# A change to a kernel

A Trainium2 kernel in Tile for eight cores. Each change is traced through the code before it is run; then its result is given, and at the end why.

## The inputs

From the reference program:

~~~python
kernel_name = 'mk_macaron_d1_jaxref_r4_628b62'
_drawn_inputs = setup_float32
def setup_float32(seed: int=0):
    np.random.seed(seed)
    _w = jnp.asarray
    def _L0_attn_setup():
        import jax, jax.numpy as jnp
        import numpy as np
        N_HEAD = 16
        EPS = 1e-05
        ROPE_BASE = 10000.0
        key = jax.random.key(0)
        ks = jax.random.split(key, 6)
        B, T, C = (2, 512, 256)
        s = 0.02
        return {'x': jax.random.normal(ks[0], (B, T, C), dtype=jnp.float32), 'wq': jax.random.normal(ks[1], (C, C), dtype=jnp.float32) * s, 'wk': jax.random.normal(ks[2], (C, C), dtype=jnp.float32) * s, 'wv': jax.random.normal(ks[3], (C, C), dtype=jnp.float32) * s, 'wproj': jax.random.normal(ks[4], (C, C), dtype=jnp.float32) * s, 'g_rms': jnp.ones((C // N_HEAD,), dtype=jnp.float32)}
    _L0_attn_in = _L0_attn_setup()
    def _L0_ffn_setup():
        import jax, jax.numpy as jnp
        import numpy as np
        D_MODEL = 256
        EXPERT_DIM = 1024
        N_EXPERTS = 8
        CAP_FACTOR = 0.5
        key = jax.random.key(0)
        ks = jax.random.split(key, 7)
        inp = {'input': jax.random.normal(ks[0], (4, 1024, D_MODEL), dtype=jnp.float32), 'w_switch': jax.random.normal(ks[1], (D_MODEL, N_EXPERTS), dtype=jnp.float32) * 0.02, 'b_switch': jnp.zeros((N_EXPERTS,), jnp.float32), 'w1': jax.random.normal(ks[2], (N_EXPERTS, D_MODEL, EXPERT_DIM), dtype=jnp.float32) * 0.02, 'b1': jnp.zeros((N_EXPERTS, EXPERT_DIM), jnp.float32), 'w2': jax.random.normal(ks[3], (N_EXPERTS, EXPERT_DIM, D_MODEL), dtype=jnp.float32) * 0.02, 'b2': jnp.zeros((N_EXPERTS, D_MODEL), jnp.float32)}
        return inp
    _L0_ffn_in = _L0_ffn_setup()
    _d = {'L0_attn_x': _L0_attn_in['x'], 'L0_attn_wq': _L0_attn_in['wq'], 'L0_attn_wk': _L0_attn_in['wk'], 'L0_attn_wv': _L0_attn_in['wv'], 'L0_attn_wproj': _L0_attn_in['wproj'], 'L0_attn_g_rms': _L0_attn_in['g_rms'], 'L0_ffn_w_switch': _L0_ffn_in['w_switch'], 'L0_ffn_b_switch': _L0_ffn_in['b_switch'], 'L0_ffn_w1': _L0_ffn_in['w1'], 'L0_ffn_b1': _L0_ffn_in['b1'], 'L0_ffn_w2': _L0_ffn_in['w2'], 'L0_ffn_b2': _L0_ffn_in['b2']}
    _x0 = _d['L0_attn_x']
    _d['L0_attn_x'] = jax.random.normal(jax.random.fold_in(jax.random.key(0), 1), (8, 1024, 256), dtype=_x0.dtype)
    del _x0
    return _d
def setup_float32(seed=0):
    import zlib
    import numpy as np
    out = dict(_drawn_inputs(seed))
    spreads = {'L0_attn_g_rms': (1.0, 0.6),
     'L0_ffn_b_switch': (0.0, 0.1),
     'L0_ffn_b1': (0.0, 0.1),
     'L0_ffn_b2': (0.0, 0.1)}
    factors = {'L0_attn_wq': 4.119, 'L0_attn_wk': 4.151, 'L0_attn_wv': 2.873}
    for name, (base, spread) in spreads.items():
        noise = np.random.default_rng([zlib.crc32(name.encode()), seed]).standard_normal(out[name].shape)
        drawn = base * np.exp(spread * noise) if base else spread * noise
        out[name] = jnp.asarray(drawn.astype(out[name].dtype))
    for name, factor in factors.items():
        out[name] = (out[name] * factor).astype(out[name].dtype)
    return out
def setup_inputs():
    return {k: jnp.asarray(v).astype(jnp.bfloat16) for k, v in setup_float32(0).items()}
~~~

## The kernel

This version passes the check below.

~~~python
import numpy as np
import ml_dtypes
import concourse.tile as tile
import concourse.bass as bass
from concourse.libnrt import CoreAddress, logical_to_physical_core_id
from concourse.replica_groups import get_dma_mask_from_physical
from concourse import mybir
BF = mybir.dt.bfloat16
F32 = mybir.dt.float32
F16 = mybir.dt.float16
I32 = mybir.dt.int32
ACT = mybir.ActivationFunctionType
OP = mybir.AluOpType
AX = mybir.AxisListType
ET = mybir.EngineType
CH = 512
TOK = 1024
CAP = 512
EPS = 1e-5
def input_shard_spec():
    return {"L0_attn_x": (("core_a", "core_b", "hbm"), None, None)}
def _rope_tables():
    inv = (1.0 / 10000.0 ** (np.arange(0, 16, 2, dtype=np.float32) / np.float32(16))).astype(np.float32)
    fr = np.outer(np.arange(1024, dtype=np.float32), inv).astype(np.float32)
    def rb(a):
        u = a.astype(np.float32).view(np.uint32)
        u = ((u + 0x7FFF + ((u >> 16) & 1)) & 0xFFFF0000).astype(np.uint32)
        return u.view(np.float32)
    c, s = rb(np.cos(fr)), rb(np.sin(fr))
    cos = np.zeros((16, 1024), np.float32)
    sin = np.zeros((16, 1024), np.float32)
    for d in range(16):
        cos[d] = c[:, d % 8]
        sin[d] = s[:, d % 8] if d < 8 else -s[:, d % 8]
    return cos, sin
def kernel(tc, ins, outs):
    nc = tc.nc
    x_d = ins["L0_attn_x"]
    out_d = outs[0]
    p = np.arange(128)
    ident = np.eye(128, dtype=np.float32)
    tri = (p[:, None] < p[None, :]).astype(np.float32)
    blk16 = ((p[:, None] // 16) == (p[None, :] // 16)).astype(np.float32) / 16.0
    gsel = (p[:, None] == (p[None, :] % 16)).astype(np.float32)
    gswp = (p[:, None] == ((p[None, :] + 8) % 16)).astype(np.float32)
    bfc = np.concatenate([ident, tri, np.ones((128, 128), np.float32), blk16, gsel, gswp], axis=1)
    misc = np.zeros((128, 32), np.float32)
    for j in range(8):
        misc[:, 16 + j] = p + 128 * j
    misc[:, 4] = (p // 16) % 2 == 0
    misc[:, 5] = (p // 16) % 2 == 1
    misc[:, 8:16] = np.arange(8)[None, :]
    f32c = np.concatenate([ident, misc], axis=1)
    cos16, sin16 = _rope_tables()
    pidm = (np.arange(8)[None, :] < np.arange(8)[:, None]).astype(np.float32)
    t_bfc = nc.inline_tensor(bfc.astype(ml_dtypes.bfloat16), name="c_bf")
    t_f32 = nc.inline_tensor(f32c, name="c_f32")
    t_rope = nc.inline_tensor(np.tile(np.concatenate([cos16, sin16], axis=1), (8, 1)).astype(ml_dtypes.bfloat16), name="c_rope")
    t_pid = nc.inline_tensor(pidm, name="c_pid")
    from contextlib import ExitStack
    with ExitStack() as ctx:
        cp = ctx.enter_context(tc.tile_pool(name="const", bufs=1))
        wp = ctx.enter_context(tc.tile_pool(name="work", bufs=1))
        rp = ctx.enter_context(tc.tile_pool(name="rot", bufs=2))
        psum = {}
        def psum_pool(name, banks):
            if psum:
                psum["stack"].close()
            psum["stack"] = ExitStack()
            psum["pool"] = psum["stack"].enter_context(tc.tile_pool(name=name, bufs=1, space=bass.MemoryType.PSUM))
            psum["banks"] = banks
        psum_pool("psum_head", 8)
        def sbig():
            return psum["pool"].tile([128, 2, 512], F32, tag="s", bufs=2, name="s")
        def fps(dtype=F32, shape=(128, 512)):
            return psum["pool"].tile(list(shape), dtype, tag="f", bufs=psum["banks"], name="f")
        def ops():
            return psum["pool"].tile([128, 512], F32, tag="o", bufs=1, name="o")
        def xps(ex):
            return fps()[:]
        x_sb = cp.tile([128, 8, 256], BF, name="x_sb")
        cbf = cp.tile([128, 768], BF, name="cbf")
        for hf in range(2):
            nc.sync.dma_start(out=x_sb[:, 4 * hf:4 * hf + 4], in_=x_d[0, 512 * hf:512 * hf + 512].rearrange("(b p) d -> p b d", p=128))
            if hf == 0:
                nc.sync.dma_start(out=cbf[:], in_=t_bfc[:])
        wsw = cp.tile([128, 2, 8], BF, name="wsw")
        nc.sync.dma_start(out=wsw[:], in_=ins["L0_ffn_w_switch"][:].rearrange("(k p) e -> p k e", p=128))
        cf = cp.tile([128, 160], F32, name="cf")
        nc.sync.dma_start(out=cf[:], in_=t_f32[:])
        bsw = cp.tile([128, 8], F32, name="bsw")
        nc.gpsimd.dma_start(out=bsw[:], in_=ins["L0_ffn_b_switch"][:].partition_broadcast(128))
        nc.scalar.preload_act_table_set("natural_log_exp_and_others")
        b2p = cp.tile([128, 256], BF, name="b2p")
        nc.gpsimd.memset(b2p[:], 0.0)
        nc.scalar.dma_start(out=b2p[0:8], in_=ins["L0_ffn_b2"][:, :])
        gz = cp.tile([128, 1], BF, name="gz")
        nc.gpsimd.memset(gz[:], 0.0)
        nc.scalar.dma_start(out=gz[0:16, :], in_=ins["L0_attn_g_rms"][:].rearrange("(d o) -> d o", o=1))
        fp = ctx.enter_context(tc.tile_pool(name="ffn", bufs=1))
        attention = ExitStack()
        ap = attention.enter_context(tc.tile_pool(name="att", bufs=1))
        qk = ap.tile([128, 2, 1024], BF, name="qk")
        km = [ap.tile([128, 2, 1024], BF, name=f"km{i}") for i in range(2)]
        va = ap.tile([128, 8, 16, 32], BF, name="va")
        early = ExitStack()
        ep = early.enter_context(tc.tile_pool(name="early", bufs=1))
        b1s = ep.tile([128, 1024], BF, name="b1s")
        nc.gpsimd.memset(b1s[:], 0.0)
        nc.scalar.dma_start(out=b1s[0:8], in_=ins["L0_ffn_b1"][:, :])
        w1 = cp.tile([128, 8, 2, 1024], BF, name="w1")
        w2 = cp.tile([128, 8, 8, 256], BF, name="w2")
        wnat = ep.tile([128, 4, 2, 256], BF, name="wnat")
        rope = cp.tile([128, 2048], BF, name="rope")
        for e in range(8):
            nc.sync.dma_start(out=w1[:, e], in_=ins["L0_ffn_w1"][e].rearrange("(k p) h -> p k h", p=128))
            nc.sync.dma_start(out=w2[:, e], in_=ins["L0_ffn_w2"][e].rearrange("(p m) d -> p m d", m=8))
            if e == 0:
                for i, nm in enumerate(("wq", "wk", "wv", "wproj")):
                    nc.sync.dma_start(out=wnat[:, i], in_=ins["L0_attn_" + nm][:].rearrange("(b p) c -> p b c", p=128))
                nc.sync.dma_start(out=rope[:], in_=t_rope[:])
        pid = nc.gpsimd.partition_id()
        pmask = cp.tile([1, 8], F32, name="pmask")
        nc.gpsimd.dma_start(out=pmask[:], in_=t_pid[bass.ds(pid, 1), :])
        identb, trib, onesb, blkb, gselb, gswpb = (cbf[:, i * 128:(i + 1) * 128] for i in range(6))
        identf = cf[:, 0:128]
        pcol = [cf[:, 144 + j:145 + j] for j in range(8)]
        par = [cf[:, 132 + j:133 + j] for j in range(2)]
        iota8 = cf[:, 136:144]
        epsc = cp.tile([128, 1], F32, name="epsc")
        nc.vector.memset(epsc[:], EPS)
        ones_w = cp.tile([128, 8], BF, name="ones_w")
        nc.vector.memset(ones_w[:], 1.0)
        onesh = cp.tile([128, 128], F16, name="onesh")
        nc.vector.memset(onesh[:], 1.0)
        ones1f = cp.tile([1, 128], F32, name="ones1f")
        nc.vector.memset(ones1f[:], 1.0)
        iotaT = cp.tile([128, CH], F16, name="iotaT")
        nc.gpsimd.iota(iotaT[:], [[1, CH]], base=0, channel_multiplier=0, allow_small_or_imprecise_dtypes=True)
        wswf = cp.tile([128, 2, 8], F32, name="wswf")
        nc.vector.tensor_copy(wswf[:], wsw[:])
        pc = fps()
        for k in range(2):
            nc.tensor.matmul(pc[:, 0:8], lhsT=onesb, rhs=wsw[:, k, :], start=(k == 0), stop=(k == 1))
        csw = cp.tile([128, 8], F32, name="csw")
        nc.vector.tensor_copy(csw[:], pc[:, 0:8])
        def drain(gen):
            while True:
                try:
                    next(gen)
                except StopIteration as stop:
                    return stop.value
        def sorted_buffers(pool):
            d = dict(pool=pool)
            d["xs"] = [pool.tile([128, 2, 2 * CH], BF, name=f"xsc{c}") for c in range(2)]
            d["ys"] = [pool.tile([128, 2, 2 * CH], BF, name=f"ysc{c}") for c in range(2)]
            d["ye"] = [pool.tile([128, 2, 2 * CH], BF, name=f"ye{i}") for i in range(2)]
            for t in d["ye"]:
                nc.gpsimd.memset(t[:], 0.0)
            for t in d["xs"]:
                nc.vector.memset(t[:, :, CH:2 * CH], 0.0)
            return d
        buf_a = sorted_buffers(ep)
        nc.gpsimd.memset(va[:], 1.0)
        xln = wp.tile([128, 8, 256], BF, name="xln")
        x1 = wp.tile([128, 8, 256], F32, name="x1")
        b1c = cp.tile([128, 8, 8], F32, name="b1c")
        b2c = cp.tile([128, 2, 8], F32, name="b2c")
        wT = cp.tile([128, 3, 2, 256], BF, name="wT")
        wS = cp.tile([128, 2, 2, 256], BF, name="wS")
        wpT = cp.tile([128, 4, 256], BF, name="wpT")
        gcol = cp.tile([128, 2], F32, name="gcol")
        def bias_prep(wq):
            pb = fps(dtype=BF, shape=(128, 1024))
            for m in range(8):
                nc.tensor.transpose(pb[:, m * 128:(m + 1) * 128], b1s[:].rearrange("p (c m) -> p m c", m=8)[:, m, :], identb)
            nc.vector.tensor_copy(b1c[:], pb[:].rearrange("p (m c) -> p m c", c=128)[:, :, 0:8])
            pb = fps(dtype=BF, shape=(128, 256))
            for k in range(2):
                nc.tensor.transpose(pb[:, k * 128:(k + 1) * 128], b2p[:, k * 128:(k + 1) * 128], identb)
            nc.vector.tensor_copy(b2c[:], pb[:].rearrange("p (k c) -> p k c", c=128)[:, :, 0:8])
        def weight_prep(wq):
            for i in range(3):
                for kc in range(2):
                    pt = fps(dtype=BF, shape=(128, 256))
                    for ob in range(2):
                        nc.tensor.transpose(pt[:, ob * 128:(ob + 1) * 128], wnat[:, i, ob, kc * 128:(kc + 1) * 128], identb)
                    nc.scalar.copy(wT[:, i, kc, :], pt[:, 0:256])
                    if i < 2:
                        v = wT[:, i, kc, :].rearrange("p (h t d) -> p h t d", t=2, d=8)
                        o = wS[:, i, kc, :].rearrange("p (h t d) -> p h t d", t=2, d=8)
                        nc.gpsimd.tensor_copy(o[:, :, 0, :], v[:, :, 1, :])
                        nc.gpsimd.tensor_copy(o[:, :, 1, :], v[:, :, 0, :])
            pg = fps()
            nc.tensor.matmul(pg[:, 0:1], lhsT=gselb, rhs=gz[:], start=True, stop=True)
            nc.tensor.matmul(pg[:, 1:2], lhsT=gswpb, rhs=gz[:], start=True, stop=True)
            nc.scalar.copy(gcol[:], pg[:, 0:2])
            nc.scalar.activation(rope[:, 0:1024], rope[:, 0:1024], ACT.Copy, scale=gcol[:, 0:1])
            nc.scalar.activation(rope[:, 1024:2048], rope[:, 1024:2048], ACT.Copy, scale=gcol[:, 1:2])
        wpp = ep.tile([128, 2, 4, 4, 32], BF, name="wpp")
        def spread_projection():
            nc.gpsimd.memset(wpp[:], 0.0)
            for ob in range(2):
                for a in range(2):
                    for b in range(2):
                        v = wnat[:, 3, ob, a * 128:(a + 1) * 128].rearrange("p (r b d) -> p r b d", b=2, d=16)
                        nc.gpsimd.tensor_copy(wpp[:, ob, a * 2 + b, :, 0:16], v[:, :, b, :])
        def projection_prep():
            for g in range(4):
                pt = fps(dtype=BF, shape=(128, 256))
                for ob in range(2):
                    nc.tensor.transpose(pt[:, ob * 128:(ob + 1) * 128], wpp[:, ob, g].rearrange("p r d -> p (r d)"), identb)
                nc.scalar.copy(wpT[:, g, :], pt[:, 0:256])
                yield
        def moments(src, nb):
            st = rp.tile([128, nb, 6], F32, tag="ln_st", name="ln_st", padded_shape=[128, 8, 6])
            mv = rp.tile([128, nb, 2], F32, tag="ln_mv", name="ln_mv", padded_shape=[128, 8, 2])
            for b in range(nb):
                nc.vector.bn_stats(st[:, b, :], src[:, b, :])
                if b % 2:
                    yield
            for b in range(nb):
                nc.vector.bn_aggr(mv[:, b, :], st[:, b, :])
            yield
            rstd = rp.tile([128, nb], F32, tag="ln_rstd", name="ln_rstd", padded_shape=[128, 8])
            lnv = rp.tile([128, nb], F32, tag="ln_lnv", name="ln_lnv", padded_shape=[128, 8])
            nc.scalar.activation(lnv[:], mv[:, :, 1], ACT.Ln, bias=epsc[:, 0:1])
            nc.scalar.activation(rstd[:], lnv[:], ACT.Exp, scale=-0.5)
            yield
            return mv, rstd
        def normal(src, nb, mv, rstd, out_bf, ex):
            if ex:
                nmr = rp.tile([128, nb], F32, tag="ln_nmr", name="ln_nmr", padded_shape=[128, 8])
                nc.vector.scalar_tensor_tensor(nmr[:], mv[:, :, 0], -1.0, rstd[:], op0=OP.mult, op1=OP.mult)
            for b in range(nb):
                if ex:
                    nc.scalar.activation(out_bf[:, b, :], src[:, b, :], ACT.Identity, bias=nmr[:, b:b + 1], scale=rstd[:, b:b + 1])
                else:
                    nc.vector.tensor_scalar(
                        out_bf[:, b, :], src[:, b, :], mv[:, b, 0:1], rstd[:, b:b + 1], op0=OP.subtract, op1=OP.mult)
            yield
        def products(src, c, exact_bf16, ex):
            dt = BF if exact_bf16 else F32
            pl = psum["pool"].tile([128, 32], F32, tag="f", bufs=psum["banks"], name="pl", padded_shape=[128, 512])
            w = wsw if exact_bf16 else wswf
            for h in range(0, 4, 2):
                xT = fp.tile([128, 512], dt, tag="xT", name="xT", bufs=2, padded_shape=[128, 1024 if exact_bf16 else 512])
                pt = fps(dtype=dt, shape=(128, 512))
                ptv = pt[:].rearrange("p (b k t) -> p b k t", b=2, k=2)
                for b in range(2):
                    for k in range(2):
                        nc.tensor.transpose(ptv[:, b, k, :], src[:, 4 * c + h + b, k * 128:(k + 1) * 128],
                                            identb if exact_bf16 else identf)
                (nc.scalar.copy if ex else nc.vector.tensor_copy)(xT[:], pt[:])
                yield
                for b in range(2):
                    for k in range(2):
                        nc.tensor.matmul(pl[:, (h + b) * 8:(h + b + 1) * 8], lhsT=xT[:, (2 * b + k) * 128:(2 * b + k + 1) * 128], rhs=w[:, k, :],
                                         start=(k == 0), stop=(k == 1))
            yield
            return pl
        def logits(src, c, pl, L, ex):
            nb, b0 = 4, 4 * c
            src, xl = src[:, b0:b0 + nb, :], xln[:, b0:b0 + nb, :]
            mv, rstd = yield from moments(src, nb)
            S = [128, nb, 8]
            def t8(nm, dtype=F32):
                return rp.tile(S, dtype, name=nm, bufs=2)
            l1 = t8("r_l1")
            nc.vector.tensor_tensor(l1[:], csw[:].unsqueeze(1).to_broadcast(S), mv[:, :, 0:1].to_broadcast(S), op=OP.mult)
            l2 = t8("r_l2")
            nc.vector.tensor_tensor(l2[:], pl[:].rearrange("p (b e) -> p b e", e=8), l1[:], op=OP.subtract)
            l3 = t8("r_l3")
            nc.vector.tensor_tensor(l3[:], l2[:], rstd[:].unsqueeze(2).to_broadcast(S), op=OP.mult)
            nc.vector.tensor_tensor(L[:, b0:b0 + nb, :], l3[:], bsw[:].unsqueeze(1).to_broadcast(S), op=OP.add)
            yield
            yield from normal(src, nb, mv, rstd, xl, ex)
        def both(src, c, exact_bf16, L, ex):
            pl = yield from products(src, c, exact_bf16, ex)
            yield from logits(src, c, pl, L, ex)
        def routing(tag):
            return dict(oh=wp.tile([128, 8, 8], BF, name="oh" + tag), slot=wp.tile([128, 8], F32, name="slot" + tag),
                        off=wp.tile([128, 2, 2, 8], F32, name="off" + tag), ti=wp.tile([1, 32], I32, name="ti" + tag),
                        tot=wp.tile([128, 8], F32, name="tot" + tag))
        def route(r, L, c):
            S = [128, 4, 8]
            L, oh, slot, off, ti = L[:, 4 * c:4 * c + 4, :], r["oh"][:, 4 * c:4 * c + 4, :], r["slot"][:, 4 * c:4 * c + 4], r["off"], r["ti"]
            def t8(nm, dtype=F32, shape=S):
                return rp.tile(shape, dtype, name=nm, bufs=2)
            mx = t8("r_mx", shape=[128, 4])
            nc.vector.tensor_reduce(mx[:], L, axis=AX.X, op=OP.max)
            lt = t8("r_lt")
            nc.vector.tensor_tensor(lt[:], L, mx[:].unsqueeze(2).to_broadcast(S), op=OP.is_lt)
            cand = t8("r_cand")
            nc.vector.scalar_tensor_tensor(cand[:], lt[:], 64.0, iota8.unsqueeze(1).to_broadcast(S), op0=OP.mult, op1=OP.add)
            best = t8("r_best", shape=[128, 4])
            nc.vector.tensor_reduce(best[:], cand[:], axis=AX.X, op=OP.min)
            nc.vector.tensor_tensor(oh, cand[:], best[:].unsqueeze(2).to_broadcast(S), op=OP.is_equal)
            below = t8("r_below", BF)
            nc.vector.tensor_tensor(below[:], iota8.unsqueeze(1).to_broadcast(S), best[:].unsqueeze(2).to_broadcast(S), op=OP.is_gt)
            yield
            pr = fps()
            prv = pr[:, 0:32].rearrange("p (b e) -> p b e", e=8)
            nc.tensor.matmul(prv, lhsT=trib, rhs=oh, start=True, stop=False)
            for k in range(1, 4):
                nc.tensor.matmul(prv[:, k:4, :], lhsT=onesb, rhs=oh[:, 0:4 - k, :], start=False, stop=False)
            for k in range(4):
                nc.tensor.matmul(prv, lhsT=onesb, rhs=below[:, k:k + 1, :].to_broadcast(S), start=False, stop=(k == 3))
            for i, v in enumerate((below[:], oh)):
                for k in range(4):
                    nc.tensor.matmul(pr[:, 32 + 8 * i:40 + 8 * i], lhsT=onesb, rhs=v[:, k, :], start=(k == 0), stop=(k == 3))
            yield
            s2 = t8("r_s2")
            nc.vector.tensor_tensor(s2[:], prv, oh, op=OP.mult)
            nc.vector.tensor_reduce(slot, s2[:], axis=AX.X, op=OP.add)
            nc.vector.tensor_copy(off[:, c], pr[:, 32:48].rearrange("p (i e) -> p i e", e=8))
            nc.vector.tensor_copy(ti[:, 8 + 8 * c:16 + 8 * c], off[0:1, c, 0, :])
            if c == 0:
                nc.vector.tensor_copy(ti[:, 24:32], off[0:1, 0, 1, :])
            else:
                nc.vector.tensor_tensor(r["tot"][:], off[:, 0, 1, :], off[:, 1, 1, :], op=OP.add)
                nc.vector.tensor_scalar(ti[:, 0:8], r["tot"][0:1, :], 1.0, float(CH), op0=OP.max, op1=OP.min)
            yield
        why = "counts of tokens, clamped to the chunk by the routing"
        def w1t(e, k, m):
            return w1[:, e, k, :].rearrange("p (c m) -> p m c", m=8)[:, m, :]
        def load_regs(ap, engines, lo, hi):
            return nc.values_load_multi_w_load_instructions(ap, engines=engines, min_val=lo, max_val=hi,
                                                            skip_runtime_bounds_check_because=why)[1]
        def counts(r):
            ti = r["ti"]
            wid = load_regs(ti[0:1, 0:8], (ET.DVE, ET.PE, ET.Activation), 1, CH)
            offs = [load_regs(ti[0:1, 8 + 8 * c:16 + 8 * c], (ET.DVE, ET.Pool), 0, CH) for c in range(2)]
            w0 = load_regs(ti[0:1, 24:32], (ET.DVE, ET.Pool), 0, CH)
            r["regs"] = wid, offs, w0
        def slot_diagonals(r, d, c):
            if c == 0:
                r["dg"] = d["pool"].tile([128, 8, 128], F16, name="dg", bufs=1)
            for b in range(4 * c, 4 * c + 4):
                nc.gpsimd.tensor_scalar(r["dg"][:, b, :], identf, r["slot"][:, b:b + 1], None, op0=OP.mult)
        def sort(r, d, c, ex):
            perm = d["pool"].tile([128, 4, CH], BF, tag="perm", name="perm", bufs=2)
            for b in range(4):
                nc.vector.tensor_scalar(perm[:, b, :], iotaT[:], r["slot"][:, 4 * c + b:4 * c + b + 1], None, op0=OP.is_equal)
                if b % 2:
                    yield
            for k in range(2):
                ps = fps()
                for b in range(4):
                    nc.tensor.matmul(ps[:], lhsT=xln[:, 4 * c + b, k * 128:(k + 1) * 128], rhs=perm[:, b, :],
                                     start=(b == 0), stop=(b == 3))
                (nc.scalar.copy if k and ex else nc.vector.tensor_copy)(d["xs"][c][:, k, 0:CH], ps[:])
                yield
        def experts(r, d):
            xs, yo, yeb, pool = d["xs"], d["ys"], d["ye"], d["pool"]
            wid, offs, w0 = r["regs"]
            ex = True
            sh = []
            def set_shapes(e):
                s_pe, s_v, s_a = nc.tensor.shape_register(e), nc.vector.shape_register(e), nc.scalar.shape_register(e)
                nc.tensor.move_shape([s_pe], [[(1, wid[e])]])
                nc.vector.move_shape([s_v], [[(1, wid[e])]])
                if ex:
                    nc.scalar.move_shape([s_a], [[(1, wid[e])]])
                sh.append((s_pe, s_v, s_a))
            xes, hTs = {}, {}
            def gather(e):
                xe = xes[e] = pool.tile([128, 2, 2 * CH], BF, tag="xe", name="xe", bufs=2)
                nc.vector.tensor_copy(xe[:, :, 0:CH], xs[0][:, :, bass.ds(offs[0][e], CH)])
                nc.vector.tensor_copy(xe[:, :, bass.ds(w0[e], CH)], xs[1][:, :, bass.ds(offs[1][e], CH)])
            def stage1(e):
                set_shapes(e)
                s_pe, s_v, s_a = sh[e]
                xe = xes[e]
                hT = hTs[e] = fp.tile([128, 8, CH], BF, tag="hT", name="hT", bufs=2)
                for m in range(8):
                    ph = xps(ex)
                    for k in range(2):
                        nc.tensor.matmul(ph[:, 0:CH].shape_from_register(s_pe), lhsT=w1t(e, k, m),
                                         rhs=xe[:, k, 0:CH].shape_from_register(s_pe), start=(k == 0), stop=(k == 1))
                    if ex and m != 6:
                        nc.scalar.activation(hT[:, m, :].shape_from_register(s_a), ph[:, 0:CH].shape_from_register(s_a),
                                             ACT.Relu, bias=b1c[:, m, e:e + 1])
                    else:
                        nc.vector.tensor_scalar(hT[:, m, :].shape_from_register(s_v), ph[:, 0:CH].shape_from_register(s_v),
                                                b1c[:, m, e:e + 1], 0.0, op0=OP.add, op1=OP.max)
                    if m % 4 == 3:
                        yield
            def stage2(e):
                s_pe, s_v, s_a = sh[e]
                hT = hTs.pop(e)
                ye = yeb[e % 2]
                for dblk in range(2):
                    py = xps(ex)
                    for m in range(8):
                        nc.tensor.matmul(py[:, 0:CH].shape_from_register(s_pe),
                                         lhsT=w2[:, e, m, dblk * 128:(dblk + 1) * 128],
                                         rhs=hT[:, m, :].shape_from_register(s_pe), start=(m == 0), stop=(m == 7))
                    if ex and dblk == 0 and e % 2:
                        nc.scalar.activation(ye[:, dblk, 0:CH].shape_from_register(s_a), py[:, 0:CH].shape_from_register(s_a),
                                             ACT.Identity, bias=b2c[:, dblk, e:e + 1])
                    else:
                        nc.vector.tensor_scalar(ye[:, dblk, 0:CH].shape_from_register(s_v), py[:, 0:CH].shape_from_register(s_v),
                                                b2c[:, dblk, e:e + 1], None, op0=OP.add)
                    if dblk == 0:
                        yield
                (nc.gpsimd if e < 6 else nc.vector).tensor_copy(yo[0][:, :, bass.ds(offs[0][e], CH)], ye[:, :, 0:CH])
                nc.gpsimd.tensor_copy(yo[1][:, :, bass.ds(offs[1][e], CH)], ye[:, :, bass.ds(w0[e], CH)])
                yield
            gather(0)
            yield
            for e in range(9):
                if e < 7:
                    gather(e + 1)
                a = stage1(e) if e < 8 else iter(())
                b = stage2(e - 1) if e else iter(())
                next(a, None)
                next(b, None)
                yield
                next(a, None)
                next(b, None)
                yield
        def unsort_prep(r, d):
            slot, pool = r["slot"], d["pool"]
            dg = r["dg"]
            r["permT"] = []
            for c in range(2):
                psl = fps()
                nc.tensor.matmul(psl[:], lhsT=onesh[:], rhs=dg[:, 4 * c:4 * c + 4, :].rearrange("p b t -> p (b t)"), start=True, stop=True)
                srow = pool.tile([128, CH], F16, name="srow", bufs=1)
                nc.scalar.copy(srow[:], psl[:])
                yield
                permT = pool.tile([128, 4, CH], BF, tag="perm", name="permT", bufs=2)
                r["permT"].append(permT)
                for j in range(4):
                    nc.vector.tensor_scalar(permT[:, j, :], srow[:], pcol[j], None, op0=OP.is_equal)
                yield
        def unsort(r, d, c, emit, act):
            permT, yc, pool = r["permT"][c], d["ys"][c], d["pool"]
            ys = pool.tile([128, 4, 256], BF, name="yst", tag="yst", bufs=2)
            for h in range(0, 4, 2):
                pt = fps(dtype=BF, shape=(128, 2, 256))
                for j in range(2):
                    for k in range(2):
                        nc.tensor.transpose(pt[:, j, k * 128:(k + 1) * 128], yc[:, k, (h + j) * 128:(h + j + 1) * 128], identb)
                (nc.scalar.copy if act and h else nc.vector.tensor_copy)(ys[:, h:h + 2, :], pt[:])
            yield
            for b in range(4):
                po = fps()
                g = 4 * c + b
                for j in range(4):
                    nc.tensor.matmul(po[:, 0:256], lhsT=permT[:, j, b * 128:(b + 1) * 128], rhs=ys[:, j, :],
                                     start=(j == 0), stop=(j == 3))
                emit(g, po[:, 0:256])
                yield
        def send_counts(r, tag):
            every = wp.tile([1, 8, 8], F32, name="every" + tag)
            with tc.collective(replica_groups=[list(range(8))], shared_outs=[every[:]], sems=1) as cc:
                (recv,) = cc.sems
                cc.remote_dma_broadcast_einops(every[:], r["tot"][0:1, :], remote_sem=recv, repeat="R p f -> S p R f")
                yield
                cc.wait_inc(recv, 16, acquire=[every[:]])
            yield every
        def keep_half(r, every, tag):
            em = rp.tile([1, 8, 8], F32, name="em", bufs=1)
            nc.vector.tensor_tensor(em[:], every[:], pmask[:].unsqueeze(2).to_broadcast([1, 8, 8]), op=OP.mult)
            b0 = rp.tile([1, 8], F32, name="b0", bufs=1)
            nc.vector.tensor_reduce(b0[:], em[:].rearrange("p r e -> p e r"), axis=AX.X, op=OP.add)
            pb = fps()
            nc.tensor.matmul(pb[:, 0:8], lhsT=ones1f[:], rhs=b0[:], start=True, stop=True)
            base = rp.tile([128, 8], F32, name="base", bufs=1)
            nc.vector.tensor_copy(base[:], pb[:, 0:8])
            yield
            off = r["off"]
            b2 = rp.tile([128, 2, 8], F32, name="bb", bufs=1)
            nc.vector.tensor_tensor(b2[:], base[:].unsqueeze(1).to_broadcast([128, 2, 8]), off[:, :, 0, :], op=OP.subtract)
            nc.vector.tensor_tensor(b2[:, 1, :], b2[:, 1, :], off[:, 0, 1, :], op=OP.add)
            k2 = rp.tile([128, 2, 4, 8], F32, name="k2", bufs=1)
            nc.vector.tensor_tensor(k2[:], r["oh"][:].rearrange("p (c b) e -> p c b e", c=2),
                                    b2[:].unsqueeze(2).to_broadcast([128, 2, 4, 8]), op=OP.mult)
            pos = rp.tile([128, 8], F32, name="pos", bufs=1)
            nc.vector.tensor_reduce(pos[:], k2[:].rearrange("p c b e -> p (c b) e"), axis=AX.X, op=OP.add)
            nc.vector.tensor_tensor(pos[:], pos[:], r["slot"][:], op=OP.add)
            hk = r["hk"] = wp.tile([128, 8], F32, name="hk" + tag)
            nc.vector.tensor_scalar(hk[:], pos[:], float(CAP), 0.5, op0=OP.is_lt, op1=OP.mult)
            yield
        bias_prep(ep)
        La = wp.tile([128, 8, 8], F32, name="La")
        ra = routing("a")
        pls = [drain(products(x_sb, c, True, True)) for c in range(2)]
        for c in range(2):
            drain(logits(x_sb, c, pls[c], La, True))
            drain(route(ra, La, c))
        later = []
        phase = [0]
        def together(mains, *fills):
            fills = list(fills)
            left = len(fills)
            with tc.manual_schedule(engines={ET.PE, ET.DVE, ET.Activation, ET.Pool}):
                for main in mains:
                    phase[0] += 1
                    main, need = main if isinstance(main, tuple) else (main, 0)
                    while fills and left - len(fills) < need:
                        drain(fills.pop(0))
                    for _ in main:
                        if later:
                            later.pop(0)()
                        while fills:
                            try:
                                next(fills[0])
                                break
                            except StopIteration:
                                fills.pop(0)
                phase[0] += 1
                while later:
                    later.pop(0)()
                for f in fills:
                    drain(f)
        def delay(n):
            for _ in range(n):
                yield
        spread_projection()
        for c in range(2):
            slot_diagonals(ra, buf_a, c)
        weight_prep(ep)
        drain(sort(ra, buf_a, 0, True))
        counts(ra)
        drain(sort(ra, buf_a, 1, True))
        def fill(r, d, tag, to, src, *more):
            sent = send_counts(r, tag)
            next(sent)
            yield from unsort_prep(r, d)
            for m in more:
                yield from m
            every = next(sent)
            drain(sent)
            yield
            yield from keep_half(r, every, tag)
            yield from skip_half(r, tag, to, src)
        def skip_half(r, tag, to, src):
            hd = wp.tile([128, 8], F32, name="hd" + tag)
            nc.vector.tensor_scalar(hd[:], r["hk"][:], -1.0, 0.5, op0=OP.mult, op1=OP.add)
            for g in range(8):
                nc.vector.scalar_tensor_tensor(to[:, g, :], xln[:, g, :], hd[:, g:g + 1], src[:, g, :], op0=OP.mult, op1=OP.add)
                if g % 2:
                    yield
        def emit1(g, py):
            nc.vector.scalar_tensor_tensor(x1[:, g, :], py, ra["hk"][:, g:g + 1], x1[:, g, :], op0=OP.mult, op1=OP.add)
        together([experts(ra, buf_a)], delay(1), fill(ra, buf_a, "a", x1, x_sb, projection_prep()))
        def inputs(hf, ex, xa, xaT):
            src = x1[:, 4 * hf:4 * hf + 4, :]
            mv, rstd = yield from moments(src, 4)
            if ex:
                yield from normal(src[:, 0:2], 2, mv[:, 0:2], rstd[:, 0:2], xa[:, 0:2], False)
                yield from normal(src[:, 2:4], 2, mv[:, 2:4], rstd[:, 2:4], xa[:, 2:4], True)
            else:
                yield from normal(src, 4, mv, rstd, xa, False)
            for k in range(2):
                pt = fps(dtype=BF)
                for b in range(4):
                    nc.tensor.transpose(pt[:, b * 128:(b + 1) * 128], xa[:, b, k * 128:(k + 1) * 128], identb)
                (nc.scalar.copy if ex and k else nc.vector.tensor_copy)(xaT[:, k, :], pt[:, 0:512])
                yield
        def heads(hf, i, a, xaT, temps):
            hs = slice(hf * 512, hf * 512 + 512)
            sq, t1, t2, rr, lnm = temps()
            p0, p1 = fps()[:], fps()[:]
            for kc in range(2):
                nc.tensor.matmul(p0[:, 0:512], lhsT=wT[:, i, kc, a * 128:(a + 1) * 128],
                                 rhs=xaT[:, kc, :], start=(kc == 0), stop=(kc == 1))
            for kc in range(2):
                nc.tensor.matmul(p1[:, 0:512], lhsT=wS[:, i, kc, a * 128:(a + 1) * 128],
                                 rhs=xaT[:, kc, :], start=(kc == 0), stop=(kc == 1))
            nc.scalar.activation(sq, p0[:, 0:512], ACT.Square)
            nc.vector.tensor_tensor(t1, p0[:, 0:512], rope[:, hf * 512:hf * 512 + 512], op=OP.mult)
            nc.vector.tensor_tensor(t2, p1[:, 0:512], rope[:, 1024 + hf * 512:1024 + hf * 512 + 512], op=OP.mult)
            yield
            pm = fps()[:]
            nc.tensor.matmul(pm[:, 0:512], lhsT=blkb, rhs=sq, start=True, stop=True)
            nc.scalar.activation(lnm, pm[:, 0:512], ACT.Ln, bias=epsc[:, 0:1])
            nc.scalar.activation(rr, lnm, ACT.Exp, scale=-0.5)
            nc.vector.tensor_tensor(t1, t1, t2, op=OP.add)
            yield
            if i == 0:
                nc.vector.tensor_tensor(qk[:, a, hs], t1, rr, op=OP.mult)
            else:
                for b in range(2):
                    nc.vector.scalar_tensor_tensor(km[b][:, a, hs], t1, par[b], rr, op0=OP.mult, op1=OP.mult)
            yield
        def values_of(hf, xaT):
            for kb in range(4):
                pv = fps()
                for kc in range(2):
                    nc.tensor.matmul(pv[:, 0:256], lhsT=xaT[:, kc, kb * 128:(kb + 1) * 128], rhs=wT[:, 2, kc, :],
                                     start=(kc == 0), stop=(kc == 1))
                nc.vector.tensor_copy(va[:, 4 * hf + kb, :, 0:16], pv[:, 0:256].rearrange("p (h d) -> p h d", d=16))
                if kb % 2:
                    yield
        def first_temps():
            g = fp.tile([128, 8, CH], BF, tag="hT", name="hT", bufs=2)
            ln = fp.tile([128, 512], F32, tag="xT", name="lnm", bufs=2)
            return g[:, 0], g[:, 1], g[:, 2], g[:, 3], ln[:]
        def temps():
            def t(nm, bufs=1):
                return ar.tile([128, 512], BF, name=nm, bufs=bufs)[:]
            return t("sq"), t("t1", 2), t("t2"), t("rr"), ar.tile([128, 512], F32, name="lnm", tag="dn")[:]
        first = fp.tile([128, 4, CH], BF, name="first", bufs=1)
        xa0, xaT0 = first[:, 0:2].rearrange("p a (b d) -> p (a b) d", d=256), first[:, 2:4]
        def qkv_second():
            xa = ar.tile([128, 4, 256], BF, name="xa")
            xaT = ar.tile([128, 2, 512], BF, name="xaT")
            yield from inputs(1, False, xa, xaT)
            for i in (1, 0):
                for a in range(2):
                    yield from heads(1, i, a, xaT, temps)
            yield from values_of(1, xaT)
        shuf = [16 + (i % 16) for i in range(32)]
        def attend(q0, nq, kbs, finish):
            per = 512 // nq
            units = [(g, s) for g in range(4) for s in range(0, len(kbs), per)]
            Ps, po = {}, {}
            def scores(u, rp2):
                g, s0 = u
                a, b = g // 2, g % 2
                if rp2 == 0:
                    Ps[u] = ar.tile([128, 4, 512], BF, name="P", tag="P", bufs=3)
                P = Ps[u]
                s = sbig()
                for j in range(2):
                    r = rp2 * 2 + j
                    sl = slice(32 * r, 32 * r + 32)
                    for i in range(per):
                        kb = kbs[s0 + i]
                        nc.tensor.matmul(s[:, j, i * nq:(i + 1) * nq], lhsT=km[b][sl, a, kb * 128:(kb + 1) * 128],
                                         rhs=qk[sl, a, q0:q0 + nq], start=True, stop=True, tile_position=(32 * r, 0))
                nc.scalar.activation(P[:, 2 * rp2:2 * rp2 + 2, :], s[:], ACT.Exp, scale=0.25)
            def values(u):
                g, s0 = u
                a, b = g // 2, g % 2
                if s0 == 0:
                    po[g] = ops()
                P = Ps.pop(u)
                for i in range(per):
                    kb = kbs[s0 + i]
                    for r in range(4):
                        h = 8 * a + 2 * r + b
                        nc.tensor.matmul(po[g][32 * r:32 * r + 32, 0:nq], lhsT=va[:, kb, h, :], rhs=P[:, r, i * nq:(i + 1) * nq],
                                         start=(s0 + i == 0), stop=(s0 + i == len(kbs) - 1), tile_position=(0, 32 * r))
                if s0 + per >= len(kbs):
                    finish(g, po.pop(g))
            for i, u in enumerate(units):
                scores(u, 0)
                yield
                scores(u, 1)
                if i:
                    values(units[i - 1])
                yield
            values(units[-1])
        def store_partial(g, po):
            nc.vector.tensor_copy(osum[:, g, :], po[:])
        yTs = {}
        def normalise(q0, nq, partial):
            def f(g, po):
                if g == 0:
                    yTs[q0] = ar.tile([128, 4, 512], BF, name="yT", tag="yT", bufs=1)
                yT = yTs[q0]
                osb = ar.tile([128, 512], F32, name="osb", tag="osb", bufs=2)
                if partial:
                    nc.vector.tensor_tensor(osb[:, 0:nq], po[:, 0:nq], osum[:, g, 0:nq], op=OP.add)
                else:
                    nc.vector.tensor_copy(osb[:, 0:nq], po[:, 0:nq])
                dn = ar.tile([128, 512], F32, name="dn", tag="dn")
                later.append(lambda: nc.vector.stream_shuffle(dn[:, 0:nq], osb[:, 0:nq], shuf))
                for i in range(0, nq, 128):
                    later.append(lambda i=i: nc.vector.reciprocal(dn[:, i:i + 128], dn[:, i:i + 128]))
                later.append(lambda: nc.vector.tensor_tensor(yT[:, g, 0:nq], osb[:, 0:nq], dn[:, 0:nq], op=OP.mult))
            return f
        def project(q0, nq, after):
            while phase[0] <= after or later:
                yield
            yT = yTs[q0]
            for tb in range(nq // 128):
                blk = q0 // 128 + tb
                pr = fps()
                for g in range(4):
                    nc.tensor.matmul(pr[:, 0:256], lhsT=yT[:, g, tb * 128:(tb + 1) * 128], rhs=wpT[:, g, :],
                                     start=(g == 0), stop=(g == 3))
                nc.vector.tensor_tensor(x1[:, blk, :], pr[:, 0:256], x1[:, blk, :], op=OP.add)
                yield
        drain(unsort(ra, buf_a, 0, emit1, True))
        drain(inputs(0, True, xa0, xaT0))
        for i in (1, 0):
            drain(heads(0, i, 0, xaT0, first_temps))
        drain(unsort(ra, buf_a, 1, emit1, True))
        drain(values_of(0, xaT0))
        early.close()
        ar = attention.enter_context(tc.tile_pool(name="attr", bufs=1))
        osum = ar.tile([128, 4, 512], BF, name="osum")
        psum_pool("psum_att", 3)
        start = phase[0]
        Lb = wp.tile([128, 8, 8], F32, name="Lb")
        together([attend(0, 512, [0, 1, 2, 3], store_partial), (attend(0, 512, [4, 5, 6, 7], normalise(0, 512, True)), 3),
                  attend(512, 512, list(range(8)), normalise(512, 512, False))],
                 heads(0, 1, 1, xaT0, temps), heads(0, 0, 1, xaT0, temps), qkv_second(), project(0, 512, start + 2), both(x1, 0, False, Lb, False))
        psum_pool("psum_tail", 8)
        drain(project(512, 512, 0))
        attention.close()
        lp = ctx.enter_context(tc.tile_pool(name="late", bufs=1))
        buf_b = sorted_buffers(lp)
        drain(both(x1, 1, False, Lb, True))
        rb = routing("b")
        for c in range(2):
            drain(route(rb, Lb, c))
            slot_diagonals(rb, buf_b, c)
        for c in range(2):
            drain(sort(rb, buf_b, c, True))
            if c == 0:
                counts(rb)
        x3 = x_sb
        def emit2(g, z):
            nc.vector.scalar_tensor_tensor(x3[:, g, :], z, rb["hk"][:, g:g + 1], x1[:, g, :], op0=OP.mult, op1=OP.add)
        pid_s = nc.sync.partition_id()
        PIECE = 2
        pieces = 8 // PIECE
        allx = [lp.tile([128, 8, PIECE * 256], BF, name=f"allx{i}") for i in range(pieces)]
        def assemble(cc, i):
            blocks = slice(PIECE * i, PIECE * (i + 1))
            mine = x3[:, blocks, :].rearrange("p b d -> p (b d)")
            for arm in tc.SwitchCoreId([ET.Pool], n=128):
                rank = arm.logical % 8
                first = arm.logical - rank
                def route_to(src, dst):
                    a, b = (logical_to_physical_core_id(c, arm.node_id_4) for c in (src, dst))
                    return CoreAddress.from_physical(b), get_dma_mask_from_physical(a, b)
                if rank:
                    to, mask = route_to(arm.logical, first)
                    cc.remote_dma(allx[i][:, rank, :], mine, remote_sem=cc.sems[i], pid=to.pnc, routing_id=to.rid, dma_engine_mask=mask)
                else:
                    if i == 0:
                        cc.wait_entry_barrier(synchronizes=[t[:] for t in allx])
                    n = sum(bin(route_to(first + r, first)[1]).count("1") for r in range(1, 8))
                    cc.wait_inc(cc.sems[i], n, acquire=[allx[i][:]])
            with tc.If(pid_s == 0):
                for r in range(8):
                    src = allx[i][:, r, :].rearrange("p (b d) -> p b d", d=256) if r else x3[:, blocks, :]
                    nc.sync.dma_start(out=out_d[r, PIECE * 128 * i:PIECE * 128 * (i + 1)].rearrange("(b p) d -> p b d", p=128), in_=src)
        together([experts(rb, buf_b)], delay(1), fill(rb, buf_b, "b", x1, x1))
        with tc.collective(replica_groups=[list(range(8))], shared_outs=[t[:] for t in allx], sems=pieces) as cc:
            for c in range(2):
                rest = unsort(rb, buf_b, c, emit2, True)
                next(rest)
                for i in range(pieces // 2):
                    for _ in range(PIECE):
                        next(rest, None)
                    assemble(cc, pieces // 2 * c + i)
                drain(rest)
        psum["stack"].close()
~~~

## The check

Each version is built for the chip and then run in the instruction-level simulator with its race detector on. The run must end, and the outputs must be finite and agree with the reference within bounds. A version can fail by a data race, a semaphore race, a deadlock, NaN or inf, wrong values, a read of memory that it has not written, or a refusal by the build. The simulator fills memory that was never written with NaN and refuses most reads of bytes that still belong to an earlier tile. Tile gives a tile its slot at its first write; tiles of one tag take their slots in the order in which the code first writes them, while other ready work may be reordered; a deadlock over slots is found when the kernel is built.

## Change 1, to the kernel above

~~~diff
--- before.py
+++ after.py
@@ -626,14 +626,14 @@
                     Ps[u] = ar.tile([128, 4, 512], BF, name="P", tag="P", bufs=3)
                 P = Ps[u]
                 s = sbig()
-                for j in range(2):
-                    r = rp2 * 2 + j
+                sv = s[:].rearrange("p j (i q) -> p (j i) q", i=2)
+                half = slice(256 * rp2, 256 * rp2 + 256)
+                kb = kbs[s0]
+                for r in range(4):
                     sl = slice(32 * r, 32 * r + 32)
-                    for i in range(per):
-                        kb = kbs[s0 + i]
-                        nc.tensor.matmul(s[:, j, i * nq:(i + 1) * nq], lhsT=km[b][sl, a, kb * 128:(kb + 1) * 128],
-                                         rhs=qk[sl, a, q0:q0 + nq], start=True, stop=True, tile_position=(32 * r, 0))
-                nc.scalar.activation(P[:, 2 * rp2:2 * rp2 + 2, :], s[:], ACT.Exp, scale=0.25)
+                    nc.tensor.matmul(sv[:, r, :], lhsT=km[b][sl, a, kb * 128:(kb + 1) * 128],
+                                     rhs=qk[sl, a, q0 + 256 * rp2:q0 + 256 * rp2 + 256], start=True, stop=True, tile_position=(32 * r, 0))
+                nc.scalar.activation(P[:, :, half], sv, ACT.Exp, scale=0.25)
             def values(u):
                 g, s0 = u
                 a, b = g // 2, g % 2
~~~

### Trace

1. The diff has one hunk, inside `scores` of `attend`. The loops over `j` and `i` are replaced by a view `sv = s[:].rearrange("p j (i q) -> p (j i) q", i=2)`, a slice `half`, one `kb = kbs[s0]`, and a loop over all four `r`. Each matmul now writes `sv[:, r, :]` from 256 query columns. The `ACT.Exp` now goes from `sv` to `P[:, :, half]`. Touched: PSUM tag "s" (two slots of two banks), tag "P", and the reads of `km` and `qk`. Pool tags, allocations and semaphores written by hand are unchanged.

2. Shapes first. `s` is `[128, 2, 512]` F32, so `j` steps 2 KiB, which is one bank. With `i=2`, `q` is 256. Merging `(j i)` gives a stride of 256 elements and a count of 4, which is uniform because 2·256 = 512. So `sv` is `[128, 4, 256]`: `sv[:, 0]` is bank 0 bytes 0–1023, `sv[:, 1]` is bank 0 bytes 1024–2047, and `sv[:, 2]` and `sv[:, 3]` are the two halves of bank 1. Each matmul output of 1 KiB stays inside one bank. The view is legal.

3. Is the single `kb` enough? Every call has `nq` 512: `attend(0, 512, [0, 1, 2, 3], ...)`, `attend(0, 512, [4, 5, 6, 7], ...)` and `attend(512, 512, list(range(8)), ...)`. So `per = 512 // nq` is 1 and `i` only took the value 0. `kbs[s0]` covers every key block: s0 = 0 gives the first, s0 = 3 the last of the first call, s0 = 7 the last of the third. No block is dropped.

4. Do the values land where `values` reads them? Trip u = (0, 0), rp2 = 0: `half` is 0:256, and for r = 0..3 the moving operand is `qk[sl, a, 0:256]`. The Exp writes `P[:, r, 0:256]` for all r. rp2 = 1 writes `P[:, r, 256:512]` from queries 256:512. For the third call, rp2 = 1 reads queries 768:1024, inside the 1024 columns. Afterwards `P` is full, indexed by r and query, and `values` reads `rhs=P[:, r, i * nq:(i + 1) * nq]` with the same meaning. `values(units[i - 1])` is written after both score halves of the earlier unit. The arithmetic is the same as before.

5. Are the operands of all four `r` written by rp2 = 0? Formerly rp2 = 0 read rows 0–63 of `km` and `qk`; now it reads rows 0–127. `heads` writes all 128 partitions in one instruction: `nc.vector.tensor_tensor(qk[:, a, hs], ...)` and `scalar_tensor_tensor(km[b][:, a, hs], ...)`. For a = 1 the two `heads` fills precede: each has three yields, and g = 2 starts at unit 8, after 16 main steps of one fill advance each. The second call has need 3, so `qkv_second` is finished before it. Nothing unwritten is read.

6. Does `start=True` on two matmuls of one bank destroy data? The flag clears the written bits of the bank, not the data, and each matmul is a whole group (`start=True, stop=True`). The matmul of r = 1 into bytes 1024–2047 clears bits that r = 0 set, but nothing later accumulates onto the columns of r = 0. On this count the two halves of the bank coexist.

7. The Exp as an ACT instruction: input `sv` is 128 × 1024 F32 in PSUM across two banks, as before; output `P[:, :, half]` is `[128, 4, 256]` bf16 in SBUF with row step 512. Both shapes agree. The input footprint covers exactly the four matmul outputs, so Tile makes it wait for them. Slot reuse of tag "s" with `bufs=2` still waits for the Exp of two halves before.

8. Which row tiles share a bank? Before the change, with `r = rp2 * 2 + j` and output `s[:, j, ...]`, bank 0 of a tile took only row tile 2·rp2 and bank 1 only row tile 2·rp2 + 1. Trip (0, 0), rp2 = 0: row 0 to bank 0, row 32 to bank 1. Each bank had one row tile between two Exp reads.

9. After the change, the same trip issues: r = 0, `tile_position=(0, 0)`, bank 0 columns 0–255; r = 1, `(32, 0)`, bank 0 columns 256–511; r = 2, `(64, 0)`, bank 1 columns 0–255; r = 3, `(96, 0)`, bank 1 columns 256–511. The stationary operand is `km[b][sl, a, kb * 128:(kb + 1) * 128]`, 32 rows by 128 columns, so each output spans all 128 partitions and so all four quadrants. Two different row tiles therefore write the same bank and the same quadrants, back to back.

10. Does anything order r = 0 against r = 1? Both are TensorE instructions, with no wait between them and no other engine touching the bank. Queue order is what remains. The Trainium skill's TensorE page says that matmuls on distinct row groups run concurrently, starting about 4 ns apart, and complete in program order. With 256 columns each they overlap for nearly their whole stream. Completing in order does not keep their write streams apart.

11. Do disjoint columns save it? The Trainium skill's PSUM page says different row tiles cannot access the same bank at the same time, that software must synchronise them, and that two such TensorE writes into one bank × quadrant raise `PSUM_COLLISION`, at four or more fp32 columns per matmul. Here there are 256. A different address in the same bank still collides.

12. Does Tile add the missing wait? Its bank tracking serialises two engines on a bank; a pair of TensorE instructions gets queue order only, which falls short exactly across row tiles within one PSUM tile. r = 0 and r = 1 share one `s` tile. So the pair stays unordered, on the first unit and on every later one: u = (2, 1), rp2 = 1 pairs r = 2 and r = 3 in bank 1 of its slot in the same way, and so does the last unit (3, 7).

13. Could the `values` matmuls be a second fault? They use `tile_position=(0, 32 * r)`, which are column tiles writing partitions `32 * r:32 * r + 32` of one bank. Distinct column tiles may share a bank, and the hunk leaves them alone.

14. Weighing. Shapes, values, written bytes and slot reuse all close. The one fault found is that row tiles 0 and 1 (and 2 and 3) write the same PSUM bank with nothing between them, at the very first `scores` call on every schedule. Addresses are disjoint, so finite wrong values are less likely to be met before the conflict itself. The forecast is a PSUM bank conflict reported as a race; the remaining doubt is whether the check watches pairs of row tiles.

Verdict before the run: it fails with a data race (chance of passing: 9 in 100).

### Result

The version failed with a data race.

~~~text
concourse.bass_interp.WorkerRaceCondition: Worker process crashed during simulation: 1 (exit code 1), 2 (exit code 1), 3 (exit code 1), 4 (exit code 1), 5 (exit code 1), 6 (exit code 1), 7 (exit code 1), 8 (exit code 1)
Worker 1 raised bass_rust.PsumBankConflict: PSUM bank conflict (core 0): PE WRITE(s_1336) and the earlier PE WRITE(s_1336) both use PSUM bank 0, partitions 0-31, and nothing orders them: the earlier instruction is PE instruction #895 and engine PE is only synchronized with PE instructions through #893. PSUM collision: two Tensor Engine matmuls from different row tiles (stationary operands at SBUF partitions 0 and 32, tiling mode 32x128) write the same PSUM bank quadrant (partitions 0-127 and 0-127) without ordering. The PE array runs different row tiles of one tiling mode concurrently; on trn2 [cut]
Prior Instruction I-1337 :  PE Matmult wait:S[DVE_88]>=168 out=[dt.float32@s_1336_set:[[1024, 128], [1, 256]]] in=[dt.bfloat16@qk_130_set:[[2048, 32], [1, 256]], dt.bfloat16@km0_131_set:[[2048, 32], [1, 128]]] start_tensor_calc=True stop_tensor_calc=True tile_size=(32, 128) tile_position=(0, 0) ldweights=False  layer=timed_kernel
Current Instruction I-1338 :  PE Matmult out=[dt.float32@s_1336_set+256:[[1024, 128], [1, 256]]] in=[dt.bfloat16@qk_130_set+65536:[[2048, 32], [1, 256]], dt.bfloat16@km0_131_set+65536:[[2048, 32], [1, 128]]] start_tensor_calc=True stop_tensor_calc=True tile_size=(32, 128) tile_position=(32, 0) ldweights=False  layer=timed_kernel
Prior Instruction Traceback:
File "kernel.py", line 702, in kernel
together([attend(0, 512, [0, 1, 2, 3], store_partial), (attend(0, 512, [4, 5, 6, 7], normalise(0, 512, True)), 3),
File "kernel.py", line 505, in together
for _ in main:
File "kernel.py", line 652, in attend
scores(u, 0)
~~~

## Trying a fix

Steps 9 to 12 found this: I-1337 (`tile_position=(0, 0)`) and I-1338 (`(32, 0)`, at `s_1336_set+256`) share bank 0. The message is cut after "on trn2". Each row tile needs its own bank; four banks in one `s` slot supply that and keep the query halves.

~~~diff
--- before.py
+++ after.py
@@ -72,5 +72,5 @@
         psum_pool("psum_head", 8)
         def sbig():
-            return psum["pool"].tile([128, 2, 512], F32, tag="s", bufs=2, name="s")
+            return psum["pool"].tile([128, 4, 512], F32, tag="s", bufs=1, name="s")
         def fps(dtype=F32, shape=(128, 512)):
             return psum["pool"].tile(list(shape), dtype, tag="f", bufs=psum["banks"], name="f")
@@ -627,5 +627,5 @@
                 P = Ps[u]
                 s = sbig()
-                sv = s[:].rearrange("p j (i q) -> p (j i) q", i=2)
+                sv = s[:, :, 0:256]
                 half = slice(256 * rp2, 256 * rp2 + 256)
                 kb = kbs[s0]
~~~

`sv[:, r, :]` now starts bank r of the slot, so a bank only ever takes one row tile. Tag "s" still holds four banks; with three of "f" and one of "o" the total stays eight. With one slot, each call's matmuls wait for the preceding Exp, which is traced earlier and needs nothing later, so no deadlock is expected. The remaining risk is one ACT read that spans four banks. Chance of passing: 90 in 100.

The patched version passed the check.

The pass confirms that the conflict is gone and that one ACT read over four banks is accepted; the patched version was not run on a chip. It cures the fault and keeps the query halves. It gives up the second "s" slot, so score matmuls no longer overlap the preceding Exp. "a bank only ever takes one row tile" holds among "s" tiles: full-row "f" matmuls of `psum_head` also used these banks.

## Why change 1 failed

The rule that decides it is in the Trainium skill's PSUM page: row tiles of one tiling mode must not write one bank × quadrant unordered. Before the change, `s[:, j, i * nq:(i + 1) * nq]` with `r = rp2 * 2 + j` gave each bank one row tile between two Exp reads.

A chip would be harmed: that page measured error 1004 at four or more fp32 columns per matmul, and here there are 256.

The trace in hindsight. Steps 9 to 12 decided it and hold.

Recounted: `per` = 512 // 512 = 1; four runs of 256 columns, 1 KiB each; queries 768 to 1023 for the last half; unit 8 opens g = 2 after 16 main steps, while the two `heads` fills take six; with `need` 3 `qkv_second` is finished before the second call.

The closing doubt, "whether the check watches pairs of row tiles", is settled: it does. The pair of r = 2 and r = 3 in the other bank follows from the same arithmetic but was not reached in the failing run, which stopped at the first pair. The patched version separates both pairs in one edit, so its pass does not test them singly.

To carry over. When matmuls with different `tile_position` rows have their outputs repacked, list for each PSUM bank which row tiles write it between two waits: disjoint columns of one bank × quadrant do not separate row tiles of one tiling mode, and queue order does not order them.
